# Placement in time of the layer-1 Strassen-Winograd activation sums within the hand-ordered schedule of a two-layer fused recurrence

A Trainium2 kernel in Tile, reviewed for correctness before it was run.

## The reference

~~~python
import numpy as np
import jax
import jax.numpy as jnp
def _softmax(x, axis=-1):
    return jax.nn.softmax(x, axis=axis)
def _gelu(x):
    return jax.nn.gelu(x, approximate=True)
def _silu(x):
    return jax.nn.silu(x)
def _sigmoid(x):
    return jax.nn.sigmoid(x)
def _layernorm(x, axis=-1, eps=1e-05):
    m = jnp.mean(x, axis=axis, keepdims=True)
    v = jnp.var(x, axis=axis, keepdims=True)
    return (x - m) / jnp.sqrt(v + eps)
def _scatter_add(tgt, idx, src, axis=0):
    return tgt.at[idx].add(src)
def _segment_sum(src, seg, n):
    return jax.ops.segment_sum(src, seg, n)
kernel_name = 'mk_cond_resid_d2_seqx_r2_6e4bb0'
def setup_inputs(seed: int=0):
    np.random.seed(seed)
    _w = jnp.asarray
    def _rec_inputs():
        import jax
        import jax.numpy as jnp
        _rk = jax.random.key(seed)
        x = -1.528e-05 + 0.9999 * jax.random.normal(jax.random.fold_in(_rk, 1), (128, 128, 512), jnp.float32)
        _lenS = 128 - jax.random.randint(jax.random.fold_in(_rk, 7), (128,), 0, max(1, 128 // 4) + 1, jnp.int32)
        _lenS2 = 128 - jax.random.randint(jax.random.fold_in(_rk, 8), (128,), 0, max(1, 128 // 4) + 1, jnp.int32)
        cond_1024 = -0.00608245 + 1.00131 * jax.random.normal(jax.random.fold_in(_rk, 11), (128, 512), jnp.float32)
        return (x, cond_1024)
    x, cond_1024 = _rec_inputs()
    def _L0_cond_setup():
        import jax, jax.numpy as jnp
        import numpy as np
        LATENT = 512
        key = jax.random.key(seed)
        k1, k2, k3, k4 = jax.random.split(key, 4)
        B, T, D = (64, 256, LATENT)
        h_t = jax.random.normal(k1, (B, D), dtype=jnp.float32)
        z = jax.random.normal(k2, (B, T, D), dtype=jnp.float32)
        bound = 1.0 / np.sqrt(2 * D)
        W = jax.random.uniform(k3, (D, 2 * D), minval=-bound, maxval=bound, dtype=jnp.float32)
        b = jax.random.uniform(k4, (D,), minval=-bound, maxval=bound, dtype=jnp.float32)
        alpha = jnp.full((D,), 0.1, dtype=jnp.float32)
        return {'h_t': h_t, 'z': z, 'W': W, 'b': b, 'alpha': alpha}
    _L0_cond_all = _L0_cond_setup()
    _L0_cond_in = {k: v for k, v in _L0_cond_all.items() if k in ('W', 'b', 'alpha')}
    del _L0_cond_all
    def _L1_cond_setup():
        import jax, jax.numpy as jnp
        import numpy as np
        N, T, D, H = (64, 256, 512, 512)
        key = jax.random.key(seed)
        k1, k2, k3, k4 = jax.random.split(key, 4)
        x = jax.random.normal(k1, (N, T, D), dtype=jnp.float32)
        h0 = jax.random.normal(k2, (N, H), dtype=jnp.float32)
        Wx = jax.random.normal(k3, (D, H), dtype=jnp.float32) / jnp.sqrt(jnp.float32(D))
        Wh = jax.random.normal(k4, (H, H), dtype=jnp.float32) / jnp.sqrt(jnp.float32(H))
        b = jnp.zeros((H,), dtype=jnp.float32)
        return {'x': x, 'h0': h0, 'Wx': Wx, 'Wh': Wh, 'b': b}
    _L1_cond_all = _L1_cond_setup()
    _L1_cond_in = {k: v for k, v in _L1_cond_all.items() if k in ('Wx', 'Wh', 'b')}
    del _L1_cond_all
    return {'x': x, 'cond_1024': cond_1024, 'L0_cond_W': _L0_cond_in['W'], 'L0_cond_b': _L0_cond_in['b'], 'L0_cond_alpha': _L0_cond_in['alpha'], 'L1_cond_Wx': _L1_cond_in['Wx'], 'L1_cond_Wh': _L1_cond_in['Wh'], 'L1_cond_b': _L1_cond_in['b']}
def reference(x, cond_1024, L0_cond_W, L0_cond_b, L0_cond_alpha, L1_cond_Wx, L1_cond_Wh, L1_cond_b):
    import jax
    import jax.numpy as jnp
    def _L0_cond_ref(h_t, z, W, b, alpha):
        import jax, jax.numpy as jnp
        import numpy as np
        LATENT = 512
        D = h_t.shape[-1]
        Wh = W[:, :D]
        Wz = W[:, D:]
        leak = 1.0 - alpha
        def step(h, z_t):
            gate = jax.nn.sigmoid(h @ Wh.T + z_t @ Wz.T + b)
            h_new = jnp.tanh(h * leak + gate * z_t)
            return (h_new, h_new)
        _, hs = jax.lax.scan(step, h_t, jnp.swapaxes(z, 0, 1))
        return jnp.swapaxes(hs, 0, 1)
    def _L1_cond_ref(x, h0, Wx, Wh, b):
        import jax, jax.numpy as jnp
        import numpy as np
        N, T, D, H = (64, 256, 512, 512)
        xw = jnp.einsum('ntd,dh->nth', x, Wx) + b
        def step(prev_h, xw_t):
            next_h = jnp.tanh(xw_t + prev_h @ Wh)
            return (next_h, next_h)
        _, hs = jax.lax.scan(step, h0, jnp.swapaxes(xw, 0, 1))
        return jnp.swapaxes(hs, 0, 1)
    x = x + _L0_cond_ref(cond_1024, x, L0_cond_W, L0_cond_b, L0_cond_alpha)
    x = x + _L1_cond_ref(x, cond_1024, L1_cond_Wx, L1_cond_Wh, L1_cond_b)
    return x
_drawn_inputs = setup_inputs
def setup_inputs(seed=0):
    import zlib
    import numpy as np
    out = dict(_drawn_inputs(seed))
    spreads = {'L0_cond_alpha': (0.10000000149011612, 0.6), 'L1_cond_b': (0.0, 0.1)}
    factors = {'L0_cond_b': 26.719}
    for name, (base, spread) in spreads.items():
        noise = np.random.default_rng([zlib.crc32(name.encode()), seed]).standard_normal(out[name].shape)
        drawn = base * np.exp(spread * noise) if base else spread * noise
        out[name] = jnp.asarray(drawn.astype(out[name].dtype))
    for name, factor in factors.items():
        out[name] = (out[name] * factor).astype(out[name].dtype)
    return out
~~~

## The kernel before

This version read memory that it had not written, or went out of bounds:

~~~text
RuntimeError: Attempt to read data for sbuf tensor sb_31_13592 (id: 1145) accessed memory that's potentially conflicting with
  - sb_30_13312 (line 171, id: 1123)
~~~

~~~python
from contextlib import ExitStack
import concourse.bass as bass
import concourse.tile as tile
from concourse import mybir
from concourse._compat import with_exitstack
F32 = mybir.dt.float32
AF = mybir.ActivationFunctionType
ALU = mybir.AluOpType
@with_exitstack
def kernel_body(
    ctx: ExitStack,
    tc: tile.TileContext,
    x: bass.AP,
    cond: bass.AP,
    w0: bass.AP,
    b0: bass.AP,
    alpha: bass.AP,
    wx1: bass.AP,
    wh1: bass.AP,
    b1: bass.AP,
    out: bass.AP,
):
    nc = tc.nc
    N, T, D = x.shape
    P = 128
    C = D // P
    Q = 4
    S = 32
    G = 4
    H = G // 2
    NG = T // G
    AHEAD = 2 * G
    LAG = 2 * G + 1
    assert N == P and D == Q * C * S and T % G == 0
    const = ctx.enter_context(tc.tile_pool(name="const", bufs=1))
    xpool = ctx.enter_context(tc.tile_pool(name="xpool", bufs=5))
    opool = ctx.enter_context(tc.tile_pool(name="opool", bufs=3))
    tpool = ctx.enter_context(tc.tile_pool(name="tpool", bufs=5))
    spool = ctx.enter_context(tc.tile_pool(name="spool", bufs=1))
    cpool = ctx.enter_context(tc.tile_pool(name="cpool", bufs=1))
    hpool = ctx.enter_context(tc.tile_pool(name="hpool", bufs=2))
    work = ctx.enter_context(tc.tile_pool(name="work", bufs=2))
    psum = ctx.enter_context(tc.tile_pool(name="psum", bufs=1, space=bass.MemoryType.PSUM))
    plan = []
    def at(time, fn, *args):
        plan.append((time, len(plan), fn, args))
    STATE, PRODUCT, DEEP = 3.57, 1.73, 1.56
    OUTER = 1, 5, 6, 3, 7, 2, 4
    def shares(t):
        g, k = divmod(t, G)
        if t < 5:
            return {3: [(0, 1, OUTER[5:6])], 4: [(0, 1, OUTER[6:])]}.get(t, [])
        said = (
            [(1, g - 2, OUTER[4:])], [(0, g + 1, OUTER[:4])],
            [(0, g + 1, OUTER[4:])], [(1, g - 1, OUTER[:4])],
        )[k]
        return [x for x in said if 0 <= x[1] < NG]
    start, clock = [], 24.3
    for t in range(T + LAG + 4):
        start.append(clock)
        layers = (t < T) + (t >= LAG)
        busy = STATE * layers + (STATE + 0.6 if t < G - 1 else 0.0)
        for layer, g, which in shares(t):
            busy += (DEEP if layer == 0 and g > 1 else PRODUCT) * len(which)
        clock += max(busy, STATE + (3.0 if t < T else 0.7))
    x_in = {}
    x_view = x.rearrange("(a i) t (q r) -> t q i a r", i=S, q=Q)
    o_view = out.rearrange("(a i) t (q r) -> t q i a r", i=S, q=Q)
    both = (nc.sync, nc.scalar)
    def load_x(t, engines=(nc.sync,)):
        x_in[t] = xpool.tile([P, C, P], F32, tag="x", name=f"x_{t}")
        for q in range(Q):
            engines[q % len(engines)].dma_start(out=x_in[t][q * S : (q + 1) * S], in_=x_view[t, q])
    def store(t, o):
        for q in range(Q):
            engine = both[q % 2] if t == T - 1 else nc.sync
            engine.dma_start(out=o_view[t, q], in_=o[q * S : (q + 1) * S])
    w_in = {}
    def load_w0(h, name):
        view = w0.rearrange("(a i) (h q r) -> h q i a r", i=S, h=2, q=Q)[h]
        tile_ = tpool.tile([P, C, G, P], F32, tag="T", name=f"{name}_in")
        w_in[name] = tile_.rearrange("p a m r -> p (a m) r")
        for q in range(Q):
            both[q % 2].dma_start(out=w_in[name][q * S : (q + 1) * S], in_=view[q])
    def load_w1(w, name):
        view = w.rearrange("(q c j) n -> q j c n", q=Q, c=C)
        tile_ = tpool.tile([P, C, G, P], F32, tag="T", name=f"{name}_in")
        w_in[name] = tile_.rearrange("p c m r -> p c (m r)")
        for q in range(Q):
            nc.sync.dma_start(out=w_in[name][q * S : (q + 1) * S], in_=view[q])
    rows = const.tile([S, 3, S], F32, tag="rows", name="rows")
    turned = const.tile([S, 3, S], F32, tag="turned", name="turned")
    per_feature = const.tile([P, 3, C], F32, tag="per_feature", name="per_feature")
    leak = const.tile([P, C], F32, tag="leak", name="leak")
    cond_in = work.tile([P, C, P], F32, tag="s", name="cond_in")
    condT = const.tile([P, C, P], F32, tag="condT", name="condT")
    def load_small():
        nc.gpsimd.memset(rows, 0.0)
        for i, v in enumerate((b0, alpha, b1)):
            nc.gpsimd.dma_start(
                out=rows[: Q * C, i], in_=v.rearrange("(a j) -> a j", j=S)
            )
        cond_view = cond.rearrange("(a i) (q r) -> q i a r", i=S, q=Q)
        for q in range(Q):
            nc.gpsimd.dma_start(out=cond_in[q * S : (q + 1) * S], in_=cond_view[q])
    def small_vectors():
        nc.vector.transpose(turned, rows)
        for q in range(Q):
            nc.vector.tensor_copy(
                per_feature[q * S : (q + 1) * S], turned[:, :, q * C : (q + 1) * C]
            )
        nc.vector.tensor_scalar(leak, per_feature[:, 1], -1.0, 1.0, ALU.mult, ALU.add)
    def from_natural(dst, src):
        nc.vector.transpose(
            dst.rearrange("p c (a i) -> p c a i", i=S), src.rearrange("p a (c j) -> p c a j", j=S)
        )
    def to_natural(dst, src):
        nc.vector.transpose(
            dst.rearrange("p a (c j) -> p c a j", j=S), src.rearrange("p c (a i) -> p c a i", i=S)
        )
    def transpose_w0(w_T, name, kc):
        nc.vector.transpose(
            w_T[:, kc].rearrange("p m (q i) -> p m q i", i=S),
            w_in[name].rearrange("p (q m) (c j) -> p c m q j", q=Q, j=S)[:, kc],
        )
    def permute_w1(w_P, name, kc):
        nc.scalar.copy(
            w_P[:, kc].rearrange("p m (q j) -> p m q j", q=Q),
            w_in[name][:, kc].rearrange("p (q m j) -> p m q j", q=Q, m=C),
        )
    PAIRS = {
        "left": {1: (0, 0), 2: (0, 1), 4: (1, 1)}, "right": {1: (0, 0), 2: (1, 0), 3: (1, 1)},
    }
    SUM = {5: 0, 6: 1, 7: 2, 3: 3}
    COMBINATION = {5: 0, 6: 1, 7: 2, 4: 3}
    def sums(eng, out, a, which):
        one, two, op = {
            5: (lambda: a(1, 0), lambda: a(1, 1), ALU.add),
            6: (lambda: out(0), lambda: a(0, 0), ALU.subtract),
            7: (lambda: a(0, 0), lambda: a(1, 0), ALU.subtract),
            3: (lambda: a(0, 1), lambda: out(1), ALU.subtract),
        }[which]
        eng.tensor_tensor(out(SUM[which]), one(), two(), op)
    def combinations(eng, out, b, which):
        one, two = {
            5: (lambda: b(0, 1), lambda: b(0, 0)),
            6: (lambda: b(1, 1), lambda: out(0)),
            7: (lambda: b(1, 1), lambda: b(0, 1)),
            4: (lambda: b(1, 0), lambda: out(1)),
        }[which]
        eng.tensor_tensor(out(COMBINATION[which]), one(), two(), ALU.subtract)
    banks = {}
    def bank(tag, name):
        banks[tag] = psum.tile([P, 4, P], F32, tag=tag, name=f"{tag}_{name}")
    class Layer:
        X, V, V2 = "B0", "B1", "A1"
        def __init__(self, name):
            self.name = name
            self.S, self.kept, self.pre, self.state = {}, {}, {}, {}
            self.w = const.tile([P, C, C, P], F32, tag=f"w{name}", name=f"w{name}")
            self.wh = const.tile([P, C, C, P], F32, tag=f"wh{name}", name=f"wh{name}")
            self.wc = const.tile([P, 4, 2, 2, P], F32, tag=f"wc{name}", name=f"wc{name}")
        def block(self, k, n):
            return self.w[:, 2 * k : 2 * k + 2, 2 * n : 2 * n + 2, :]
        def combine_weights(self, which, eng):
            combinations(eng, lambda j: self.wc[:, j], self.block, which)
        def act(self, g, i, k):
            return ring[g][:, 2 * k : 2 * k + 2, H * i : H * i + H, :]
        def add_up(self, g, which):
            if which == 5:
                self.S[g] = spool.tile(
                    [P, 4, 2, H, P], F32, tag=f"s{self.name}", name=f"s{self.name}_{g}"
                )
            sums(nc.gpsimd, lambda j: self.S[g][:, j], lambda i, k: self.act(g, i, k), which)
        def left(self, g, i):
            return self.S[g][:, SUM[i]] if i in SUM else self.act(g, *PAIRS["left"][i])
        def right(self, i):
            return self.wc[:, COMBINATION[i]] if i in COMBINATION else self.block(*PAIRS["right"][i])
        def multiply(self, g, i, tag, first):
            if first:
                bank(tag, f"{self.name}_{g}_{i}")
            ps = banks[tag].rearrange("p (m h) b -> p m (h b)", m=2)
            a, w = self.left(g, i), self.right(i)
            for m in range(2):
                for c in range(2):
                    nc.tensor.matmul(
                        ps[:, m], w[:, c, m, :], a[:, c],
                        start=first and m == 0 and c == 0, stop=c == 1, skip_group_check=True,
                    )
        def evacuate(self, dst, tag, half):
            for m in range(2):
                f = 2 * half + m
                nc.scalar.activation(
                    dst[:, 2 * m : 2 * m + 2], banks[tag][:, 2 * m : 2 * m + 2], AF.Identity,
                    bias=per_feature[:, 2, f : f + 1],
                )
        def keep(self, g, i, tag, half):
            s = spool.tile([P, 4, P], F32, tag=f"k{self.name}_{i}", name=f"k{self.name}_{g}_{i}")
            self.evacuate(s, tag, half)
            self.kept[i] = s
        def result(self, g, i, half):
            self.pre[g, i, half] = cpool.tile(
                [P, 4, P], F32, tag=f"c{self.name}_{i}{half}", name=f"c{self.name}_{g}_{i}{half}"
            )
            return self.pre[g, i, half]
        def add(self, g, i, half, tag, kept):
            nc.vector.tensor_tensor(self.result(g, i, half), banks[tag], self.kept[kept], ALU.add)
        def last(self, g, tag):
            self.evacuate(self.result(g, 1, 0), tag, 0)
        def products(self, g, which, time):
            X, V, V2 = self.X, self.V, self.V2
            plan_of = {
                1: (X, True, self.keep, (g, "p1", X, 0)),
                5: (V, True, self.keep, (g, "p5", V, 1)),
                6: (X, False, self.keep, (g, "u2", X, 1)),
                3: (V, False, self.add, (g, 0, 1, V, "u2")),
                7: (X, False, self.add, (g, 1, 1, X, "p5")),
                2: (V2, True, self.add, (g, 0, 0, V2, "p1")),
                4: (X, False, self.last, (g, X)),
            }
            for i in which:
                tag, first, fn, args = plan_of[i]
                at(time, self.multiply, g, i, tag, first)
                time += PRODUCT
                at(time + 0.05, fn, *args)
            return time
        def from_inputs(self, t, half):
            g, k = divmod(t, G)
            return self.pre[g, k // H, half][:, k % H :: H]
        def state_bank(self, t, half):
            self.state[t, half] = psum.tile(
                [P, 2, P], F32, tag=f"r{half}{self.name}", name=f"r{half}{self.name}_{t}"
            )
            return self.state[t, half]
        def seed(self, t, half):
            nc.scalar.copy(self.state_bank(t, half), self.from_inputs(t, half))
        def state_product(self, t, half, h):
            alone = (t, half) not in self.state
            ps = self.state_bank(t, half) if alone else self.state[t, half]
            for m in range(2):
                for c in range(C):
                    nc.tensor.matmul(
                        ps[:, m], self.wh[:, c, 2 * half + m, :], h[t - 1][:, c],
                        start=alone and m == 0 and c == 0, stop=c == C - 1, skip_group_check=True,
                    )
    INNER = 1, 2, 6, 3, 7, 4, 5
    class DeepLayer(Layer):
        X, V, V2 = "A0", "B0", "B0"
        def __init__(self, name):
            super().__init__(name)
            self.wi = const.tile([P, 2, 4, 4, P], F32, tag=f"wi{name}", name=f"wi{name}")
            self.inner, self.parts = {}, {}
        def combine_inner(self, kind, which, eng):
            out = self.wi[:, kind]
            if kind == 0:
                w = self.w.rearrange("p (k a) (n b) f -> p a b k n f", a=2, b=2)
                out = out.rearrange("p (k n) j f -> p j k n f", k=2)
                combinations(eng, lambda j: out[:, j], lambda a, b: w[:, a, b], which)
            else:
                combinations(eng, lambda j: out[:, :, j], lambda a, b: self.wc[:, :, a, b], which)
        def add_up_inner(self, g, kind, which, eng):
            if kind == 0 and which == 5:
                self.inner[g] = spool.tile([P, 2, 4, 4, P], F32, tag="inner", name=f"inner_{g}")
            out = self.inner[g][:, kind]
            if kind == 0:
                x = ring[g].rearrange("p (k a) (i b) n -> p b a i k n", a=2, b=2)
                out = out.rearrange("p (i k) j n -> p j i k n", i=2)
                sums(eng, lambda j: out[:, j], lambda b, a: x[:, b, a], which)
            else:
                sums(eng, lambda j: out[:, :, j], lambda b, a: self.S[g][:, :, a, b], which)
        def left_inner(self, g, outer, i):
            if outer in SUM:
                if i in SUM:
                    return self.inner[g][:, 1, SUM[outer], SUM[i]]
                b, a = PAIRS["left"][i]
                return self.S[g][:, SUM[outer], a, b]
            row, col = PAIRS["left"][outer]
            if i in SUM:
                return self.inner[g][:, 0, 2 * row + col, SUM[i]]
            b, a = PAIRS["left"][i]
            return ring[g][:, 2 * col + a, 2 * row + b]
        def right_inner(self, outer, i):
            if outer in COMBINATION:
                o = COMBINATION[outer]
                if i in COMBINATION:
                    return self.wi[:, 1, o, COMBINATION[i]]
                return self.wc[(slice(None), o) + PAIRS["right"][i]]
            k, n = PAIRS["right"][outer]
            if i in COMBINATION:
                return self.wi[:, 0, 2 * k + n, COMBINATION[i]]
            a, b = PAIRS["right"][i]
            return self.w[:, 2 * k + a, 2 * n + b]
        def multiply_deep(self, g, outer, tag, first):
            for n, i in enumerate(INNER):
                part, place = divmod(n, 4)
                if first and place == 0:
                    bank(f"{tag}{part}", f"{self.name}_{g}_{outer}")
                nc.tensor.matmul(
                    banks[f"{tag}{part}"][:, place], self.right_inner(outer, i),
                    self.left_inner(g, outer, i),
                    start=first and place == 0, stop=True, skip_group_check=True,
                )
        def halves(self, tag, other):
            return ((banks[f"{tag}0"], other[:, 0:4]), (banks[f"{tag}1"][:, 0:3], other[:, 4:7]))
        def keep_deep(self, g, i, tag):
            self.kept[i] = spool.tile([P, 7, P], F32, tag=f"k{self.name}_{i}", name=f"k{self.name}_{g}_{i}")
            for ps, s in self.halves(tag, self.kept[i]):
                nc.scalar.copy(s, ps)
        def part(self, g, i, half, fresh):
            if fresh:
                self.parts[g, i] = cpool.tile(
                    [P, 2, 7, P], F32, tag=f"c{self.name}_{i}", name=f"c{self.name}_{g}_{i}"
                )
            return self.parts[g, i][:, half]
        def add_deep(self, g, i, half, tag, kept):
            c = self.part(g, i, half, half == 1)
            k = self.kept[kept]
            for (ps, out), (_, s) in zip(self.halves(tag, c), self.halves(tag, k)):
                nc.vector.tensor_tensor(out, ps, s, ALU.add)
        def last_deep(self, g, tag):
            for ps, out in self.halves(tag, self.part(g, 1, 0, False)):
                nc.scalar.copy(out, ps)
        def products_deep(self, g, which, time):
            plan_of = {
                1: ("A", True, self.keep_deep, (g, "p1", "A")),
                5: ("B", True, self.keep_deep, (g, "p5", "B")),
                6: ("A", False, self.keep_deep, (g, "u2", "A")),
                3: ("B", False, self.add_deep, (g, 0, 1, "B", "u2")),
                7: ("A", False, self.add_deep, (g, 1, 1, "A", "p5")),
                2: ("B", True, self.add_deep, (g, 0, 0, "B", "p1")),
                4: ("A", False, self.last_deep, (g, "A")),
            }
            for i in which:
                tag, first, fn, args = plan_of[i]
                at(time, self.multiply_deep, g, i, tag, first)
                time += DEEP
                at(time + 0.05, fn, *args)
            return time
        def evacuate(self, dst, tag, half):
            nc.scalar.copy(dst, banks[tag])
        def result(self, g, i, half):
            return self.part(g, i, half, half == 1)[:, 0:4]
        def gather(self, t, eng):
            g, k = divmod(t, G)
            c = self.parts[g, k // H]
            if k % H == 0:
                p1_p5 = c[:, :, 0:7:6]
                eng.tensor_tensor(c[:, :, 2:4], c[:, :, 2:4], p1_p5, ALU.add)
            else:
                eng.tensor_tensor(c[:, :, 4], c[:, :, 4], c[:, :, 2], ALU.add)
        def bank_of(self, t):
            self.state[t] = psum.tile([P, 2, 4, P], F32, tag="ra", name=f"ra_{t}")
            return self.state[t][:, :, 0:2]
        def seed_deep(self, t):
            g, k = divmod(t, G)
            c = self.parts[g, k // H]
            out = self.bank_of(t)
            if g == 1:
                nc.scalar.copy(out, c[:, :, k % H : 4 : H])
            elif k % H == 0:
                nc.vector.tensor_tensor(out, c[:, :, 0:3:2], c[:, :, 1:4:2], ALU.add)
            else:
                u3 = c[:, :, 4:5].broadcast_to([P, 2, 2, P])
                nc.vector.tensor_tensor(out, c[:, :, 5:7], u3, ALU.add)
        def state_product(self, t, half, h):
            for m in range(2):
                for c in range(C):
                    nc.tensor.matmul(
                        self.state[t][:, half, m], self.wh[:, c, 2 * half + m, :], h[t - 1][:, c],
                        start=False, stop=c == C - 1, skip_group_check=True,
                    )
        def input_product(self, t):
            g, k = divmod(t, G)
            ps = self.bank_of(t)
            for c in range(C):
                for m in range(C):
                    nc.tensor.matmul(
                        ps[:, m // 2, m % 2], self.w[:, c, m, :], ring[g][:, c, k],
                        start=c == 0 and m % 2 == 0, stop=False, skip_group_check=True,
                    )
    L0, L1 = DeepLayer("a"), Layer("b")
    ring = {}
    h0, h1, s0 = {-1: condT}, {-1: condT}, {}
    two = (slice(0, 2), slice(2, 4))
    def prepare_x(t):
        g, k = divmod(t, G)
        if k == 0:
            ring[g] = tpool.tile([P, C, G, P], F32, tag="T", name=f"T_{g}")
        from_natural(ring[g][:, :, k, :], x_in.pop(t))
    def at_of(t):
        g, k = divmod(t, G)
        return ring[g][:, :, k]
    def gate0(t, i):
        if i == 0:
            s0[t] = work.tile([P, C, P], F32, tag="s", name=f"s_{t}")
            h0[t] = hpool.tile([P, C, P], F32, tag="h0", name=f"h0_{t}")
        for m in range(2):
            f = 2 * i + m
            nc.scalar.activation(
                s0[t][:, f], L0.state[t][:, i, m], AF.Sigmoid, bias=per_feature[:, 0, f : f + 1]
            )
    def mix0(t, i):
        s = s0[t]
        nc.vector.tensor_tensor(s[:, two[i]], s[:, two[i]], at_of(t)[:, two[i]], ALU.mult)
        for m in (2 * i, 2 * i + 1):
            nc.vector.scalar_tensor_tensor(
                s[:, m], h0[t - 1][:, m], leak[:, m : m + 1], s[:, m], ALU.mult, ALU.add
            )
    def tanh0(t, i):
        nc.scalar.activation(h0[t][:, two[i]], s0[t][:, two[i]], AF.Tanh)
    def residual(t, i, h):
        r = at_of(t)[:, two[i]]
        nc.gpsimd.tensor_tensor(r, r, h[t][:, two[i]], ALU.add)
    def tanh1(t, i):
        if i == 0:
            h1[t] = hpool.tile([P, C, P], F32, tag="h1", name=f"h1_{t}")
        ps = L1.state.pop((t, i))
        if t == 0:
            first = work.tile([P, 2, P], F32, tag="first", name=f"first_{i}")
            nc.vector.tensor_tensor(first, ps, L1.from_inputs(t, i), ALU.add)
            ps = first
        nc.scalar.activation(h1[t][:, two[i]], ps, AF.Tanh)
    def finish(t):
        o = opool.tile([P, C, P], F32, tag="o", name=f"o_{t}")
        to_natural(o, at_of(t))
        store(t, o)
    at(0.0, load_small)
    at(0.1, load_w0, 1, "wz")
    at(0.2, load_x, 0, both)
    for n, t in enumerate((4, 5, 6, 7)):
        at(0.3 + 0.01 * n, load_x, t, (both[t % 2],))
    at(0.4, load_w0, 0, "wh0")
    at(0.5, load_x, 1)
    at(12.5, small_vectors)
    at(9.5, prepare_x, 0)
    at(9.51, load_x, 2)
    for kc in range(C):
        at(10.0 + 0.6 * kc, transpose_w0, L0.w, "wz", kc)
    at(11.9, L0.input_product, 0)
    for t, time in ((4, 12.6), (5, 13.3), (6, 14.7), (7, 15.4)):
        at(time, prepare_x, t)
    for i, time in ((5, 14.0), (6, 16.1), (7, 16.8), (4, 17.5)):
        at(time, L0.combine_weights, i, nc.vector)
    for i, time in ((5, 16.2), (6, 17.4), (3, 18.7), (7, 20.0)):
        at(time, L0.add_up, 1, i)
    L0.products(1, OUTER[:1], 14.4)
    L0.products(1, OUTER[1:5], 17.4)
    at(18.2, from_natural, condT, cond_in)
    for kc in range(C):
        at(18.9 + 0.6 * kc, transpose_w0, L0.wh, "wh0", kc)
    at(start[0] + 1.0, prepare_x, 1)
    at(start[0] + 1.01, load_x, 3)
    at(start[0] + 1.02, load_w1, wx1, "wx")
    at(start[0] + 1.03, load_w1, wh1, "wh1")
    at(start[1] + 1.0, prepare_x, 2)
    at(start[2] + 1.0, prepare_x, 3)
    for kc in range(C):
        at(start[3] + 5.0 + 0.5 * kc, permute_w1, L1.w, "wx", kc)
        at(start[4] + 5.0 + 0.5 * kc, permute_w1, L1.wh, "wh1", kc)
    for n, i in enumerate((5, 6, 7, 4)):
        at(start[1] + 1.3 * n, L0.combine_inner, 0, i, nc.gpsimd)
        at(start[2] + 1.3 * n, L0.combine_inner, 1, i, nc.gpsimd)
        at(start[5] + 1.3 * n, L1.combine_weights, i, nc.gpsimd)
    for t in range(T + LAG):
        g, k = divmod(t, G)
        now = start[t]
        if AHEAD <= t + AHEAD < T:
            at(now + 0.01, load_x, t + AHEAD)
        if t < T:
            for i in range(2):
                end = now + STATE * (1 + i) / 2
                at(now + STATE * i / 2, L0.state_product, t, i, h0)
                at(end + 0.05, gate0, t, i)
                at(end + 0.5, mix0, t, i)
                at(end + 1.75, tanh0, t, i)
                at(end + 2.3, residual, t, i, h0)
            if G <= t + 1 < T:
                if t + 1 >= 2 * G:
                    at(now + 1.0, L0.gather, t + 1, nc.vector)
                at(start[G] - 0.9 if t == G - 1 else end + 1.74, L0.seed_deep, t + 1)
            now += STATE
        if t < G - 1:
            at(now + 0.6, L0.input_product, t + 1)
            now += STATE
        u = t - LAG
        if u >= 0:
            for i in range(2):
                end = now + STATE * (1 + i) / 2
                at(now + STATE * i / 2, L1.state_product, u, i, h1)
                at(end + 0.05, tanh1, u, i)
                if u + 1 < T:
                    at(end + 0.5 if (u + 1) % G else now + STATE + 2 * PRODUCT + 0.1, L1.seed, u + 1, i)
                at(end + 0.6, residual, u, i, h1)
            at(end + 1.4, finish, u)
            now += STATE
        for layer, group, which in shares(t):
            if layer == 1:
                now = L1.products(group, which, now)
            elif group == 1:
                now = L0.products(group, which, now)
            else:
                now = L0.products_deep(group, which, now)
        if t < G:
            at((start[2] + 1.1, start[3] + 0.5, start[3] + 1.2, start[3] + 4.5)[t], prepare_x, t + AHEAD)
        elif t + AHEAD < T:
            at(max(start[t] + 2 * STATE + 1.5, 0.3 * start[t] + 0.7 * start[t + 1]), prepare_x, t + AHEAD)
        if k == 0 and t > 0:
            a, b = start[t], start[t + 1]
            at_ = lambda f: a + f * (b - a)
            if g + 1 < NG:
                for i, f in ((5, 0.0), (6, 0.12), (3, 0.4), (7, 0.5)):
                    at(at_(f), L0.add_up, g + 1, i)
                for i, f in ((5, 0.5), (6, 0.56), (3, 0.62), (7, 0.68)):
                    at(at_(f), L0.add_up_inner, g + 1, 0, i, nc.vector)
                for i, time in ((5, at_(0.85)), (6, at_(0.92)), (3, b + 0.01), (7, b + 0.02)):
                    at(time, L0.add_up_inner, g + 1, 1, i, nc.vector)
            if 0 <= g - 1 < NG:
                for i, time in ((5, b + 0.5), (6, b + 7.0), (3, start[t + 2] + 0.5), (7, start[t + 2] + 7.0)):
                    at(time, L1.add_up, g - 1, i)
    with tc.manual_schedule():
        for _, _, fn, args in sorted(plan, key=lambda p: p[:2]):
            fn(*args)
_INS = [
    "x", "cond_1024", "L0_cond_W", "L0_cond_b", "L0_cond_alpha",
    "L1_cond_Wx", "L1_cond_Wh", "L1_cond_b",
]
_OUTS = [((128, 128, 512), "float32")]
def kernel(**inputs):
    import numpy as _np
    import concourse.bacc as _bacc
    import concourse.tile as _tile
    from concourse import mybir as _mybir
    from concourse.bass_utils import run_bass_kernel_spmd as _run
    nc = _bacc.Bacc("TRN2", target_bir_lowering=False, num_devices=1)
    arrays, args = {}, []
    for name in _INS:
        a = _np.ascontiguousarray(inputs[name])
        arrays[f"in_{name}_dram"] = a
        args.append(nc.dram_tensor(f"in_{name}_dram", a.shape, _mybir.dt.from_np(a.dtype), kind="ExternalInput").ap())
    for i, (shape, dtype) in enumerate(_OUTS):
        dt = _mybir.dt.from_np(_np.dtype(dtype))
        args.append(nc.dram_tensor(f"out_{i}_dram", shape, dt, kind="ExternalOutput").ap())
    with _tile.TileContext(nc) as tc:
        kernel_body(tc, *args)
    r = _run(nc, [arrays], core_ids=[0])
    got = tuple(r.results[0][f"out_{i}_dram"] for i in range(len(_OUTS)))
    return got[0]
~~~

## The change

The kernel runs two residual recurrences over 128 time steps in one pass. Input products are computed per group of four steps by Strassen-Winograd, two levels deep for layer 0 from group 2 on (group 0 goes through the plain `input_product`, group 1 is one level) and one level for layer 1, and a hand-written plan sorts all work by estimated time. The change sets the times of layer 1's four GpSimd sums (5, 6, 3, 7) as fractions of the two steps they occupy instead of fixed microsecond offsets. The sums then keep their order and finish before the products that use them, however long a step is, including the short steps after layer 0 has ended.

~~~diff
--- before.py
+++ after.py
@@ -514,10 +514,11 @@
                     at(at_(f), L0.add_up_inner, g + 1, 0, i, nc.vector)
                 for i, time in ((5, at_(0.85)), (6, at_(0.92)), (3, b + 0.01), (7, b + 0.02)):
                     at(time, L0.add_up_inner, g + 1, 1, i, nc.vector)
             if 0 <= g - 1 < NG:
-                for i, time in ((5, b + 0.5), (6, b + 7.0), (3, start[t + 2] + 0.5), (7, start[t + 2] + 7.0)):
-                    at(time, L1.add_up, g - 1, i)
+                for n, i in enumerate((5, 6, 3, 7)):
+                    one, after = start[t + 1 + n // 2], start[t + 2 + n // 2]
+                    at(one + (0.04, 0.55)[n % 2] * (after - one), L1.add_up, g - 1, i)
     with tc.manual_schedule():
         for _, _, fn, args in sorted(plan, key=lambda p: p[:2]):
             fn(*args)
 _INS = [
~~~

## The check

The check is the build for the chip, then a run in the instruction-level simulator with its race detector on. The run must end, and the outputs must be finite and agree with the reference within bounds. The ways it can end:

A. it passes
B. a data race: two accesses to the same memory (SBUF, PSUM or DRAM) that nothing orders, a PSUM bank conflict among them
C. a semaphore race: a wait that different increments can meet, or an increment or clear that is not ordered with a wait and can change what the wait sees
D. deadlock or hang: instructions wait on each other for ever, whether the build finds the cycle, the simulator stops, or the run times out
E. NaN or inf turns up in an output or on the way
F. wrong values: finite, but they differ from the reference by more than the check allows
G. a read of memory that was never written or still holds another tile's data, or an access out of bounds
H. the build refuses the kernel: no space, an operand or instruction that the hardware rules do not allow, or a check of the builder such as low-precision accumulation
I. the chip stops the program with an error

## The review, before the run

**The earlier failure.** `sb_30` and `sb_31` are layer 1's `S[g]` tiles, with tag `sb` and one slot. Sum 3 is `a(0,1) - out(1)`, and `out(1)` is what sum 6 writes. The old times put 6 at `b + 7.0` and 3 at `start[t + 2] + 0.5`. For group 31, t = 128 and b = start[129]. Step 129 has one layer and no shares, so it lasts max(3.57, 3.57 + 0.7) = 4.27. Sum 6 therefore fell at start[130] + 2.73, after sum 3 at start[130] + 0.5. Sum 3 read a quarter of `sb_31` that was unwritten and still belonged to `sb_30`. This matches the message.

Earlier groups escaped. Group 30 has step 125 at 7.14, so 7.0 just fitted. Only the last group inverted.

**New order, group j (t = 4j+4).**
- Sum 5 is at start[4j+5] + 0.04Δ and sum 6 at + 0.55Δ. Sums 3 and 7 are at the same fractions of step 4j+6.
- Δ is positive, so 5 < 6 < 3 < 7 always holds, and all four precede start[4j+7].
- For j = 31 they fall at start[129] + 0.17 and + 2.35, then start[130] + 0.17 and + 2.35. `L1.products` starts at start[131] + 3.57. Safe.

**Single slot of `sb`.** The last reader of `sb_{j-1}` is product 7 in step 4j+4, since products 2 and 4 read `ring`. The first write of `sb_j` comes after start[4j+5]. The slot wait points backward in program order, so it adds no cycle.

**Inputs of the sums.** `residual(4j+3, 1, h0)` is at start[4j+3] + 5.87. Steps 3 and 127 last 6.57 and 14.06, so it precedes start[4j+5]. Layer 1's own residual on `ring[j]` starts in step 4j+9, after both product shares (4j+7, 4j+8). Safe.

**Indices.** `start` has 141 entries. The largest index used here is 131.

**The tail not reached before.**
- Step 132 lasts 8.76. Product 2's add is at + 7.08 and the seeds of u = 124 at + 7.13, so `pre[31,0,*]` is ready.
- `last(31)` is at start[133] + 0.05. Its reader, `seed(126)`, is in step 134.
- In a 4.27 step, `tanh1(u,1)` is at 3.62, `seed(u+1,1)` at 4.07 and the next state product at 4.27. The order holds.
- `cb_*`, `h1` and `o` tiles are reused only after readers that come earlier in the plan.

**PSUM.** Seeds are written by ScalarE or VectorE, then accumulated with `start=False`. The Trainium skill's page "PSUM — Partial Sum Buffer" says such writes do not change the written bits. The bits of `ra` are set by `input_product` in steps 0 to 3, those of `r0b`/`r1b` by the `alone` product at t = 0. No later start touches those banks. A0/A1/B0/B1 alternate between layers at k = 1, 2 and k = 3, 0 without overlap.

**Algebra.** S1 = A10+A11, S2 = S1−A00, S3 = A00−A10, S4 = A01−S2. T4 is negated, so product 4 is added in X rather than subtracted. U2, U3, U5 and U7 come out right, with the b1 half matching in each `keep`. The deep slots are P1, P2, P6, P3, P7, P4, P5. `gather` and `seed_deep` form P1+P2, U2+(P3+P5), P4+U3 and P5+U3, which is right.

**Layouts.** Feature d = q·128 + c·32 + j sits at partition q·32 + j, chunk c. The x, cond, W and bias paths and `to_natural` all agree.

**Least trust.** In step 6, `add_deep(2,1,1)` at + 5.18 opens `parts[2,1]` before `seed_deep(7)` at + 5.31 reads `parts[1,1]` in the same single slot. VectorE waits there for a later-planned ScalarE copy. That copy needs only work planned earlier, so it resolves. It is unchanged, and the earlier run got far past it. The other open matter is the final comparison, which the earlier version never reached. The arithmetic is fp32 throughout and the recurrences saturate.

A 87%, B 2%, C 1%, D 2%, E 1%, F 4%, G 2%, H 1%, I 0%.

Forecast: A.

## The result

The version passed the check. It also gave the right result on a Trainium2 chip.

## Why

**What decided the change.** The plan is sorted by time, and `for _, _, fn, args in sorted(plan, key=lambda p: p[:2])` emits the instructions in that order. A sum emitted after sum 5 has made `S[g]` but before the sum it depends on therefore reads whatever the slot holds at that point.

`sums` defines sum 3 as `a(0, 1)` minus `out(1)`, and `SUM[6]` is 1, so sum 6 must be emitted first.

The earlier version used `b + 7.0` for sum 6 and `start[t + 2] + 0.5` for sum 3. For group 31, t is 128. Step 129 has one layer and no shares, so it lasts max(3.57, 3.57 + 0.7) = 4.27. Sum 6 landed at start[130] + 2.73, behind sum 3 at start[130] + 0.5.

The printed error names `sb_31` reading memory that conflicts with `sb_30`. That is the one-slot tag `sb` with a quarter not yet written for group 31. Group 30 escaped because step 125 lasts 7.14, so 7.0 came before 7.14 + 0.5.

**Why the new times cannot invert.** The line `at(one + (0.04, 0.55)[n % 2] * (after - one), L1.add_up, g - 1, i)` puts sums 5 and 6 inside step 4j+5 and sums 3 and 7 inside step 4j+6. Both fractions lie below 1 and every step length is positive, so the order 5, 6, 3, 7 holds for any length. In group 31 the offsets are 0.17 and 2.35 in steps 129 and 130. The first product of that group is planned at start[131] + 3.57.

**The slot of `sb`.** Sum 5 opens `S[j]` after start[4j+5]. The last reader of `S[j-1]` is product 7, planned in step 4j+4. The slot wait points at earlier code.

Had the index been `start[t + n // 2]`, sum 5 would be emitted at the head of step 4j+4, ahead of that reader. This was not run.

**The inputs.** Layer 0's last residual on `ring[j]` is planned at start[4j+3] + 5.87, before the sums. Layer 1's residual overwrites `ring[j]` from step 4j+9, after the product shares in steps 4j+7 and 4j+8.

**The tail.** The earlier run stopped in group 31's sums, so this run is the first shown to reach the last seeds and stores. In step 132 the add of product 2 is at 7.08 and the seeds of u = 124 at 7.13, a margin of 0.05 in plan time. The term `2 * PRODUCT + 0.1` in the seed's time supplies it. With 0.04 instead, the plan would reach the seed of half 0 before that add had made its `pre` entry. This was not run.

**PSUM.** The four product banks, `r0b`, `r1b` and the two-bank `ra` fill all eight banks. Seeds come from ScalarE or VectorE, and the matmuls that follow use `start=False`. As the Trainium skill's page "PSUM — Partial Sum Buffer" states, engine writes leave the written bits alone. The bits come from `input_product` for steps 0 to 3 and from the `alone` product at u = 0. A `start=True` on a matmul after a seed would clear the bank's bits, and that matmul would overwrite the seed in its columns instead of adding to it.

**Not settled.** The pass shows that the cross-ordered slot in step 6 (`parts[2, 1]` opened before `seed_deep(7)`) resolves, but not how much slack it has. The size of the numerical error and the run time are not shown. No run isolates the chosen fractions.

## On a chip

A simulator pass leaves open how real engine timing and the PSUM bits left by an earlier kernel affect the result; the PSUM skill page says those bits persist within a process. The code sets the bits of every seeded bank with its own starting matmuls. For this version the stated right result on a Trainium2 chip answers the point for the run that was made; nothing shown tells its speed.

## The review in hindsight

The forecast was right. The deciding step was to put numbers on the earlier failure: "Step 129 has one layer and no shares, so it lasts max(3.57, 3.57 + 0.7) = 4.27". That tied the printed message to one inverted pair in one group. The statement "Δ is positive, so 5 < 6 < 3 < 7 always holds" then closed it for all groups instead of only the one that had failed.

Going on to the code the earlier run never reached was also sound. The 7.08 against 7.13 in step 132 is the narrowest margin found there, and it holds.

The place named as least trusted, the slot in step 6, was argued from what the waiting copy needs. The run agrees. No real flaw shows in the steps that carried the forecast.

## What to carry to other kernels

Where a hand-written plan sorts work by estimated times, compute the times for the shortest step as well as the usual one. A fixed offset that fits a full step can pass its successor in the drain after one layer has ended. Place dependent pieces as fractions of the step they occupy, then recheck the last reader of every one-slot tile. After a fix, trace the code beyond the old stopping point, since no earlier run has exercised it.
